# First version of a conditioned residual adapter: raw five-engine program with hand-written semaphores, block-diagonal batch pairs and three-way bf16 row spreading

A Trainium2 kernel in raw Bass, reviewed for correctness before it was run.

## The reference

~~~python
import numpy as np
import jax
import jax.numpy as jnp
def _softmax(x, axis=-1):
    return jax.nn.softmax(x, axis=axis)
def _gelu(x):
    return jax.nn.gelu(x, approximate=True)
def _silu(x):
    return jax.nn.silu(x)
def _sigmoid(x):
    return jax.nn.sigmoid(x)
def _layernorm(x, axis=-1, eps=1e-05):
    m = jnp.mean(x, axis=axis, keepdims=True)
    v = jnp.var(x, axis=axis, keepdims=True)
    return (x - m) / jnp.sqrt(v + eps)
def _scatter_add(tgt, idx, src, axis=0):
    return tgt.at[idx].add(src)
def _segment_sum(src, seg, n):
    return jax.ops.segment_sum(src, seg, n)
kernel_name = 'mk_cond_resid_d1_seqx_r4_3925ba'
def setup_inputs(seed: int=0):
    np.random.seed(seed)
    _w = jnp.asarray
    def _rec_inputs():
        import jax
        import jax.numpy as jnp
        _rk = jax.random.key(seed)
        x = -0.000125 + 0.9999 * jax.random.normal(jax.random.fold_in(_rk, 1), (64, 64, 256), jnp.float32)
        _lenS = 64 - jax.random.randint(jax.random.fold_in(_rk, 7), (64,), 0, max(1, 64 // 4) + 1, jnp.int32)
        _lenS2 = 64 - jax.random.randint(jax.random.fold_in(_rk, 8), (64,), 0, max(1, 64 // 4) + 1, jnp.int32)
        cond_512 = 0.0061147 + 1.02565 * jax.random.normal(jax.random.fold_in(_rk, 11), (64, 128), jnp.float32)
        return (x, cond_512)
    x, cond_512 = _rec_inputs()
    def _L0_cond_setup():
        import jax, jax.numpy as jnp
        import numpy as np
        B, S, D, H, C = (8, 1024, 256, 64, 128)
        INIT_RANGE = 0.01
        key = jax.random.key(seed)
        ks = jax.random.split(key, 6)
        return {'hidden_states': jax.random.normal(ks[0], (B, S, D), dtype=jnp.float32), 'conditions': jax.random.normal(ks[1], (B, C), dtype=jnp.float32), 'down_project': jax.random.normal(ks[2], (D, H), dtype=jnp.float32) * INIT_RANGE, 'down_gamma': jax.random.normal(ks[3], (C, H), dtype=jnp.float32), 'down_beta': jnp.zeros((C, H), dtype=jnp.float32), 'up_project': jax.random.normal(ks[4], (H, D), dtype=jnp.float32) * INIT_RANGE, 'up_gamma': jax.random.normal(ks[5], (C, D), dtype=jnp.float32), 'up_beta': jnp.zeros((C, D), dtype=jnp.float32)}
    _L0_cond_all = _L0_cond_setup()
    _L0_cond_in = {k: v for k, v in _L0_cond_all.items() if k in ('down_project', 'down_gamma', 'down_beta', 'up_project', 'up_gamma', 'up_beta')}
    del _L0_cond_all
    return {'x': x, 'cond_512': cond_512, 'L0_cond_down_project': _L0_cond_in['down_project'], 'L0_cond_down_gamma': _L0_cond_in['down_gamma'], 'L0_cond_down_beta': _L0_cond_in['down_beta'], 'L0_cond_up_project': _L0_cond_in['up_project'], 'L0_cond_up_gamma': _L0_cond_in['up_gamma'], 'L0_cond_up_beta': _L0_cond_in['up_beta']}
def reference(x, cond_512, L0_cond_down_project, L0_cond_down_gamma, L0_cond_down_beta, L0_cond_up_project, L0_cond_up_gamma, L0_cond_up_beta):
    import jax
    import jax.numpy as jnp
    def _L0_cond_ref(hidden_states, conditions, down_project, down_gamma, down_beta, up_project, up_gamma, up_beta):
        import jax, jax.numpy as jnp
        import numpy as np
        B, S, D, H, C = (8, 1024, 256, 64, 128)
        INIT_RANGE = 0.01
        dg = conditions @ down_gamma
        db = conditions @ down_beta
        ug = conditions @ up_gamma
        ub = conditions @ up_beta
        w_down = down_project[None, :, :] * dg[:, None, :] + db[:, None, :]
        down = jnp.einsum('bsd,bdh->bsh', hidden_states, w_down)
        act = jax.nn.relu(down)
        w_up = up_project[None, :, :] * ug[:, None, :] + ub[:, None, :]
        up = jnp.einsum('bsh,bhd->bsd', act, w_up)
        return up + hidden_states
    x = x + _L0_cond_ref(x, cond_512, L0_cond_down_project, L0_cond_down_gamma, L0_cond_down_beta, L0_cond_up_project, L0_cond_up_gamma, L0_cond_up_beta)
    return x
_drawn_inputs = setup_inputs
def setup_inputs(seed=0):
    import zlib
    import numpy as np
    out = dict(_drawn_inputs(seed))
    spreads = {'L0_cond_down_beta': (0.0, 0.1), 'L0_cond_up_beta': (0.0, 0.1)}
    factors = {'L0_cond_down_project': 2.7, 'L0_cond_down_gamma': 2.726, 'L0_cond_up_gamma': 2.7}
    for name, (base, spread) in spreads.items():
        noise = np.random.default_rng([zlib.crc32(name.encode()), seed]).standard_normal(out[name].shape)
        drawn = base * np.exp(spread * noise) if base else spread * noise
        out[name] = jnp.asarray(drawn.astype(out[name].dtype))
    for name, factor in factors.items():
        out[name] = (out[name] * factor).astype(out[name].dtype)
    return out
~~~

## The kernel

A first version; none has passed the check yet.

The kernel computes `2*x + up` for 64 batches, packing two batches of 64 rows into 128 partitions and processing four such pairs per group. The down projection is factored as `dg * (x @ down_project) + db * sum(x)`, so shared weights serve every batch. The per-batch up weights are built by splitting the conditioned rows into three bf16 parts and broadcasting them with a one-hot matmul. Groups are pipelined over PE, ACT, DVE and Pool with alternating buffers and explicit semaphores.

~~~python
from contextlib import ExitStack
import concourse.bass as bass
from concourse import mybir
F32 = mybir.dt.float32
BF16 = mybir.dt.bfloat16
ALU = mybir.AluOpType
ACT = mybir.ActivationFunctionType
P = 128
B, S, D = 64, 64, 256
H, C = 64, 128
J = P // S
NQ = B // J
T = 4
NG = NQ // T
DC = D // P
NT = T * S
PARTS = 3
BH = B // 2
QH = NQ // 2
def adapter_kernel(nc, x, cond, down_project, down_gamma, down_beta,
                   up_project, up_gamma, up_beta, out):
    x_groups = x.rearrange("(g i j) s d -> g (j s) i d", i=T, j=J)
    out_groups = out.rearrange("(g i j) s d -> g (j s) i d", i=T, j=J)
    with ExitStack() as ctx:
        def sbuf(name, shape, dt=F32):
            return ctx.enter_context(nc.sbuf_tensor(name, shape, dt))
        def bank(name, dt=F32):
            return ctx.enter_context(nc.psum_tensor(name, [P, 512], dt))
        def sem(name):
            return ctx.enter_context(nc.semaphore(name))
        x_sb = sbuf("x_sb", [P, NG, T, D])
        out_sb = sbuf("out_sb", [P, NG, T, D])
        cond_sb = sbuf("cond_sb", [B, C])
        up_cond = sbuf("up_cond", [C, 2, D])
        down_cond = sbuf("down_cond", [C, 2, J, H])
        dp_sb = sbuf("dp_sb", [P, DC, H])
        up_sb = sbuf("up_sb", [P, 2, D])
        ident = sbuf("ident", [P, P])
        ones = sbuf("ones", [P, H])
        onehot = sbuf("onehot", [PARTS * BH, BH], BF16)
        spread = sbuf("spread", [PARTS * BH, BH, H], BF16)
        condT = sbuf("condT", [C, B])
        condT3 = sbuf("condT3", [C, 2, PARTS, BH])
        parts = sbuf("parts", [PARTS * BH, 2, 2 * D], BF16)
        rest = sbuf("rest", [PARTS * BH, 2, 2 * D])
        coef = sbuf("coef", [P, NG, 2, T])
        xT = sbuf("xT", [P, 2, DC, T, J, S])
        scaled = sbuf("scaled", [P, 2, 2, T, S])
        down_sum = sbuf("down_sum", [P, 2, T, S])
        act = sbuf("act", [P, 2, T, P])
        w_mul = sbuf("w_mul", [P, NQ, D])
        w_add = sbuf("w_add", [P, NQ, D])
        w_up = sbuf("w_up", [P, NQ, D])
        xT_ps = [bank(f"xT_ps{c}") for c in range(DC)]
        down_ps = [bank(f"down_ps{n}") for n in range(2)]
        up_ps = [bank(f"up_ps{n}") for n in range(T // 2)]
        ug_ps = bank("ug_ps")
        ub_ps = bank("ub_ps")
        x_in = [sem(f"x_in{g}") for g in range(NG)]
        cond_in = sem("cond_in")
        up_cond_in = sem("up_cond_in")
        down_cond_in = sem("down_cond_in")
        dp_in = sem("dp_in")
        up_in = sem("up_in")
        out_done = sem("out_done")
        zeroed = sem("zeroed")
        consts_ready = sem("consts_ready")
        spread_ready = sem("spread_ready")
        condT_ps_ready = sem("condT_ps_ready")
        condT_ready = sem("condT_ready")
        coef_ps_ready = sem("coef_ps_ready")
        coef_ready = sem("coef_ready")
        rows_ps_ready = sem("rows_ps_ready")
        high_ready = sem("high_ready")
        rest_ready = sem("rest_ready")
        middle_ready = sem("middle_ready")
        rest2_ready = sem("rest2_ready")
        parts_ready = sem("parts_ready")
        xT_ps_ready = sem("xT_ps_ready")
        xT_ready = sem("xT_ready")
        ugb_ps_ready = sem("ugb_ps_ready")
        w_mul_ready = sem("w_mul_ready")
        w_add_ready = sem("w_add_ready")
        w_up_ready = sem("w_up_ready")
        down_ps_ready = sem("down_ps_ready")
        scaled_ready = sem("scaled_ready")
        down_ready = sem("down_ready")
        act_ready = sem("act_ready")
        up_ps_ready = sem("up_ps_ready")
        out_ready = sem("out_ready")
        block = ctx.enter_context(nc.Block())
        @block.sync
        def _(sp):
            sp.dma_start(x_sb[:, 0], x_groups[0]).then_inc(x_in[0], 16)
            sp.dma_start(dp_sb[:, :, :], down_project.rearrange("(c p) h -> p c h", p=P)).then_inc(dp_in, 16)
            for g in range(1, NG):
                sp.dma_start(x_sb[:, g], x_groups[g]).then_inc(x_in[g], 16)
            for g in range(NG):
                sp.wait_ge(out_ready, 2 * (g + 1))
                sp.dma_start(out_groups[g], out_sb[:, g]).then_inc(out_done, 16)
            sp.wait_ge(out_done, 16 * NG)
        @block.gpsimd
        def _(pool):
            nc.gpsimd.memset(ident[:, :], 0.0).then_inc(zeroed, 1)
            nc.gpsimd.memset(onehot[:, :], 0.0).then_inc(zeroed, 1)
            pool.wait_ge(zeroed, 1)
            nc.gpsimd.affine_select(out=ident[:, :], in_=ident[:, :], compare_op=ALU.not_equal, fill=1.0,
                                    base=0, pattern=[[-1, P]], channel_multiplier=1).then_inc(consts_ready, 1)
            for part in range(PARTS):
                pool.wait_ge(zeroed, 2 + part)
                select = nc.gpsimd.affine_select(out=onehot[:, :], in_=onehot[:, :], compare_op=ALU.not_equal,
                                                 fill=1.0, base=-BH * part, pattern=[[-1, BH]],
                                                 channel_multiplier=1)
                select.then_inc(zeroed if part < PARTS - 1 else consts_ready, 1)
            pool.wait_ge(consts_ready, 2)
            for k in range(4):
                cols = slice(k * BH // 4, (k + 1) * BH // 4)
                nc.gpsimd.tensor_copy(spread[:, cols, :], onehot[:, cols].unsqueeze(2).to_broadcast(
                    [PARTS * BH, BH // 4, H])).then_inc(spread_ready, 1)
                if k == 0:
                    nc.gpsimd.memset(ones[:, :], 1.0).then_inc(consts_ready, 1)
            nc.gpsimd.memset(act[:, :, :, :], 0.0).then_inc(consts_ready, 1)
            for n in range(NQ // 2):
                pool.wait_ge(w_mul_ready, n + 1)
                pool.wait_ge(w_add_ready, n + 1)
                nc.gpsimd.tensor_tensor(w_up[:, 2 * n:2 * n + 2, :], w_mul[:, 2 * n:2 * n + 2, :],
                                        w_add[:, 2 * n:2 * n + 2, :], ALU.add).then_inc(w_up_ready, 1)
        @block.scalar
        def _(act_e):
            act_e.dma_start(cond_sb[:, :], cond).then_inc(cond_in, 16)
            for k, src in enumerate((up_gamma, up_beta)):
                act_e.dma_start(up_cond[:, k, :], src).then_inc(up_cond_in, 16)
            for k, src in enumerate((down_gamma, down_beta)):
                for j in range(J):
                    act_e.dma_start(down_cond[:, k, j, :], src).then_inc(down_cond_in, 16)
            for k in range(2):
                for j in range(J):
                    act_e.dma_start(up_sb[j * H:(j + 1) * H, k, :], up_project).then_inc(up_in, 16)
            for n, rows in enumerate((ug_ps, ub_ps)):
                act_e.wait_ge(rows_ps_ready, n + 1)
                nc.scalar.activation(parts[:, n, :], rows[0:PARTS * BH, :], ACT.Copy).then_inc(high_ready, 1)
            def move_xT(g):
                for c in range(DC):
                    act_e.wait_ge(xT_ps_ready, DC * g + c + 1)
                    if c == 0 and g >= 2:
                        act_e.wait_ge(down_ps_ready, g - 1)
                    nc.scalar.activation(xT[:, g % 2, c].rearrange("p i j s -> p (i j s)"), xT_ps[c][:, :],
                                         ACT.Copy).then_inc(xT_ready, 1)
            def move_ub(n):
                act_e.wait_ge(ugb_ps_ready, n + 1)
                nc.scalar.activation(w_add[:, 2 * n:2 * n + 2, :].rearrange("p q d -> p (q d)"), ub_ps[:, :],
                                     ACT.Copy).then_inc(w_add_ready, 1)
            def relu(g):
                act_e.wait_ge(down_ready, g + 1)
                if g == 0:
                    act_e.wait_ge(consts_ready, 4)
                if g >= 2:
                    act_e.wait_ge(up_ps_ready, 2 * (g - 1))
                for j in range(J):
                    rows = slice(j * H, (j + 1) * H)
                    nc.scalar.activation(act[rows, g % 2, :, j * S:(j + 1) * S], down_sum[rows, g % 2],
                                         ACT.Relu).then_inc(act_ready, 1)
            for step in range(NG + 1):
                if step < NG:
                    move_xT(step)
                    move_ub(2 * step)
                if step >= 1:
                    relu(step - 1)
                if step < NG:
                    move_ub(2 * step + 1)
        @block.vector
        def _(dve):
            dve.wait_ge(condT_ps_ready, 1)
            nc.vector.tensor_copy(condT[:, :], xT_ps[0][:, 0:B]).then_inc(condT_ready, 1)
            dve.wait_ge(condT_ready, 1)
            halves = condT[:, :].rearrange("p (n b) -> p n b", b=BH)
            for part in range(PARTS):
                nc.vector.tensor_copy(condT3[:, :, part, :], halves).then_inc(condT_ready, 1)
            dve.wait_ge(coef_ps_ready, 1)
            for k in range(2):
                for j in range(J):
                    rows = slice(j * H, (j + 1) * H)
                    src = xT_ps[1][rows, k * B:(k + 1) * B].rearrange("p (g i j) -> p g i j", i=T, j=J)
                    nc.vector.tensor_copy(coef[rows, :, k, :], src[:, :, :, j]).then_inc(coef_ready, 1)
            mid, low = slice(BH, 2 * BH), slice(2 * BH, 3 * BH)
            for n, rows in enumerate((ug_ps, ub_ps)):
                dve.wait_ge(high_ready, n + 1)
                nc.vector.tensor_tensor(rest[:, n, :], rows[0:PARTS * BH, :], parts[:, n, :],
                                        ALU.subtract).then_inc(rest_ready, 1)
                dve.wait_ge(rest_ready, n + 1)
                nc.vector.tensor_copy(parts[low, n, :], rest[low, n, :]).then_inc(middle_ready, 1)
                nc.vector.tensor_copy(parts[mid, n, :], rest[mid, n, :]).then_inc(parts_ready, 1)
                dve.wait_ge(middle_ready, n + 1)
                nc.vector.tensor_tensor(rest[low, n, :], rest[low, n, :], parts[low, n, :],
                                        ALU.subtract).then_inc(rest2_ready, 1)
                dve.wait_ge(rest2_ready, n + 1)
                nc.vector.tensor_copy(parts[low, n, :], rest[low, n, :]).then_inc(parts_ready, 1)
            def multiply_w(n):
                dve.wait_ge(ugb_ps_ready, n + 1)
                if n == 0:
                    dve.wait_ge(up_in, 16 * 2 * J)
                nc.vector.tensor_tensor(w_mul[:, 2 * n:2 * n + 2, :].rearrange("p q d -> p (q d)"), ug_ps[:, :],
                                        up_sb[:, :, :].rearrange("p k d -> p (k d)"), ALU.mult).then_inc(w_mul_ready, 1)
            def add_x(g):
                for n in range(T // 2):
                    dve.wait_ge(up_ps_ready, 2 * g + n + 1)
                    tiles = slice(2 * n, 2 * n + 2)
                    nc.vector.scalar_tensor_tensor(
                        out=out_sb[:, g, tiles, :].rearrange("p i d -> p (i d)"),
                        in0=x_sb[:, g, tiles, :].rearrange("p i d -> p (i d)"), scalar=2.0,
                        in1=up_ps[n][:, :], op0=ALU.mult, op1=ALU.add).then_inc(out_ready, 1)
            def scale_down(g):
                dve.wait_ge(down_ps_ready, g + 1)
                if g >= 2:
                    dve.wait_ge(act_ready, J * (g - 1))
                factors = coef[:, g].rearrange("p k i -> p (k i)").unsqueeze(2).to_broadcast([P, 2 * T, S])
                nc.vector.tensor_tensor(scaled[:, g % 2].rearrange("p k i s -> p (k i) s"),
                                        down_ps[g % 2][:, :].rearrange("p (n s) -> p n s", s=S),
                                        factors, ALU.mult).then_inc(scaled_ready, 1)
                dve.wait_ge(scaled_ready, g + 1)
                nc.vector.tensor_tensor(down_sum[:, g % 2], scaled[:, g % 2, 0], scaled[:, g % 2, 1],
                                        ALU.add).then_inc(down_ready, 1)
            for step in range(NG + 2):
                if step < NG:
                    multiply_w(2 * step)
                if step >= 2:
                    add_x(step - 2)
                if step < NG:
                    multiply_w(2 * step + 1)
                    if step == 0:
                        dve.wait_ge(coef_ready, 2 * J)
                    scale_down(step)
        @block.tensor
        def _(pe):
            mm = nc.tensor.matmul
            pe.wait_ge(consts_ready, 1)
            pe.wait_ge(cond_in, 16)
            nc.tensor.transpose(xT_ps[0][:, 0:B], cond_sb[:, :], ident[0:B, 0:B]).then_inc(condT_ps_ready, 1)
            pe.wait_ge(condT_ready, 1)
            pe.wait_ge(down_cond_in, 16 * 2 * J)
            for k in range(2):
                last = mm(xT_ps[1][:, k * B:(k + 1) * B], down_cond[:, k].rearrange("p j h -> p (j h)"),
                          condT[:, :], start=True, stop=True)
            last.then_inc(coef_ps_ready, 1)
            pe.wait_ge(condT_ready, 1 + PARTS)
            pe.wait_ge(up_cond_in, 32)
            for n, rows in enumerate((ug_ps, ub_ps)):
                mm(rows[0:PARTS * BH, :], condT3[:, n].rearrange("p k b -> p (k b)"),
                   up_cond[:, :, :].rearrange("p k d -> p (k d)"), start=True, stop=True).then_inc(rows_ps_ready, 1)
            def transpose_x(g):
                pe.wait_ge(x_in[g], 16)
                for c in range(DC):
                    if g >= 1:
                        pe.wait_ge(xT_ready, DC * (g - 1) + c + 1)
                    elif c == 1:
                        pe.wait_ge(coef_ready, 2 * J)
                    for i in range(T):
                        last = nc.tensor.transpose(xT_ps[c][:, i * P:(i + 1) * P],
                                                   x_sb[:, g, i, c * P:(c + 1) * P], ident[:, :])
                    last.then_inc(xT_ps_ready, 1)
            def spread_rows(n):
                if n == 0:
                    pe.wait_ge(parts_ready, 4)
                else:
                    pe.wait_ge(w_mul_ready, n)
                    pe.wait_ge(w_add_ready, n)
                if 2 * n < QH:
                    pe.wait_ge(spread_ready, 2 * J * n * 4 // BH + 1)
                for q in (2 * n, 2 * n + 1):
                    first = J * (q % QH)
                    pick = spread[:, first:first + J, :].rearrange("p b h -> p (b h)")
                    for k, rows in enumerate((ug_ps, ub_ps)):
                        last = mm(rows[:, (q % 2) * D:(q % 2 + 1) * D], pick,
                                  parts[:, q // QH, k * D:(k + 1) * D], start=True, stop=True)
                last.then_inc(ugb_ps_ready, 1)
            def down(g):
                pe.wait_ge(xT_ready, DC * (g + 1))
                if g == 0:
                    pe.wait_ge(dp_in, 16)
                    pe.wait_ge(consts_ready, 3)
                if g >= 2:
                    pe.wait_ge(scaled_ready, g - 1)
                for cols, weights in ((slice(0, NT), [dp_sb[:, c, :] for c in range(DC)]),
                                      (slice(NT, 2 * NT), [ones[:, :]] * DC)):
                    for c in range(DC):
                        for j in range(J):
                            last = mm(down_ps[g % 2][j * H:(j + 1) * H, cols], weights[c],
                                      xT[:, g % 2, c, :, j, :], start=c == 0, stop=c == DC - 1)
                last.then_inc(down_ps_ready, 1)
            def up(g):
                pe.wait_ge(act_ready, J * (g + 1))
                for n in range(T // 2):
                    pe.wait_ge(w_up_ready, 2 * g + n + 1)
                    if g >= 1:
                        pe.wait_ge(out_ready, 2 * (g - 1) + n + 1)
                    for i in (2 * n, 2 * n + 1):
                        last = mm(up_ps[n][:, (i % 2) * D:(i % 2 + 1) * D], act[:, g % 2, i, :],
                                  w_up[:, T * g + i, :], start=True, stop=True)
                    last.then_inc(up_ps_ready, 1)
            for step in range(NG + 2):
                if step < NG:
                    transpose_x(step)
                    spread_rows(2 * step)
                if step >= 2:
                    up(step - 2)
                if step < NG:
                    spread_rows(2 * step + 1)
                    down(step)
_INS = ['x', 'cond_512', 'L0_cond_down_project', 'L0_cond_down_gamma', 'L0_cond_down_beta',
        'L0_cond_up_project', 'L0_cond_up_gamma', 'L0_cond_up_beta']
def kernel(**inputs):
    import numpy as _np
    import concourse.bacc as _bacc
    from concourse import mybir as _mybir
    from concourse.bass_utils import run_bass_kernel_spmd as _run
    nc = _bacc.Bacc("TRN2", target_bir_lowering=False, num_devices=1)
    arrays, args = {}, []
    for name in _INS:
        a = _np.ascontiguousarray(inputs[name])
        arrays[f"in_{name}"] = a
        args.append(nc.dram_tensor(f"in_{name}", a.shape, _mybir.dt.from_np(a.dtype), kind="ExternalInput").ap())
    args.append(nc.dram_tensor("out_0", (B, S, D), F32, kind="ExternalOutput").ap())
    adapter_kernel(nc, *args)
    r = _run(nc, [arrays], core_ids=[0])
    return r.results[0]["out_0"]
~~~

## The check

The check is the build for the chip, then a run in the instruction-level simulator with its race detector on. The run must end, and the outputs must be finite and agree with the reference within bounds. The ways it can end:

A. it passes
B. a data race: two accesses to the same memory (SBUF, PSUM or DRAM) that nothing orders, a PSUM bank conflict among them
C. a semaphore race: a wait that different increments can meet, or an increment or clear that is not ordered with a wait and can change what the wait sees
D. deadlock or hang: instructions wait on each other for ever, whether the build finds the cycle, the simulator stops, or the run times out
E. NaN or inf turns up in an output or on the way
F. wrong values: finite, but they differ from the reference by more than the check allows
G. a read of memory that was never written or still holds another tile's data, or an access out of bounds
H. the build refuses the kernel: no space, an operand or instruction that the hardware rules do not allow, or a check of the builder such as low-precision accumulation
I. the chip stops the program with an error

## The review, before the run

**Space.** The five large tensors (`x_sb`, `out_sb`, `w_mul`, `w_add`, `w_up`) take 32 KiB per partition each, 160 KiB together. The rest adds about 36 KiB, for a total near 196 KiB. The Trainium skill's SBUF page gives about 208 KiB usable on trn2. PSUM holds exactly eight one-bank tensors.

**PSUM reuse.**
- `xT_ps`: the first transposes follow the `condT_ready` wait for bank 0 and `coef_ready, 2 * J` (4 increments) for bank 1. Later groups wait for `xT_ready` at `DC * (g - 1) + c + 1`, which is ACT's copy of the same bank.
- `ug_ps`/`ub_ps`: `parts_ready, 4` follows both ACT reads and both DVE subtractions. Later trips wait for `w_mul_ready, n` and `w_add_ready, n`.
- `down_ps[g % 2]`: `scaled_ready, g - 1` is met by `scale_down(g-2)`.
- `up_ps[n]`: `out_ready, 2 * (g - 1) + n + 1` is the matching `add_x(g-1)`.

No two engines touch one bank unordered.

**SBUF reuse.**
- `xT` waits for `down_ps_ready, g - 1`.
- `act` waits for `up_ps_ready, 2 * (g - 1)`. Its off-diagonal zeros are ordered by `consts_ready, 4`.
- `down_sum` waits for `act_ready, J * (g - 1)`. That wait also orders `scaled`, because relu(g-2) follows the add that read it.
- The `rest`/`parts` chain on DVE has a wait at every read-after-write: `rest_ready`, `middle_ready`, `rest2_ready`. The high part written by ACT reaches PE through `high_ready` and then `parts_ready`.
- DVE reads `x_sb` without its own DMA wait, but PE waited for `x_in[g]` long before `up_ps_ready`.

**Semaphore counts.** The shared DMA counters are waited on only at their totals: `up_cond_in` 32, `down_cond_in` 64, `up_in` 64, `out_done` 128. `pool.wait_ge(zeroed, 1)` can see two memset increments in flight. Both are Pool's, and each core handles the first before the second, so the first completes first. `spread_ready` needs `n // 2 + 1`, and columns `4n..4n+3` do lie in chunk `n // 2`. Each compute counter has one incrementing engine.

**Deadlock.** At step s, PE's `spread_rows(2s)` needs ACT's `move_ub(2s-1)`. That sits behind `relu(s-2)`, which needs `down(s-2)`. `up(s-2)` needs `relu(s-2)` from ACT step s-1 and `add_x(s-3)` from DVE step s-1. `spread_rows(2s+1)` needs `multiply_w(2s)` and `move_ub(2s)`, both ahead of anything waiting for that step's later PE work. No cycle appears. The tails match: ACT runs to `relu(7)` at step 8, and PE and DVE to step 9.

**Written bits, the place deserving least trust.** In `down`, two groups are open at once in one bank: j=0 on partitions 0–63 and j=1 on 64–127. The PSUM page of the Trainium skill says a first matmul clears bits per bank and per 32-partition quadrant, so these groups are independent. The `ones` groups start only after the `dp_sb` groups have closed, so clearing the bits costs no data. The same call takes a three-dimensional `rhs` of 4×64 against a flat 256-column output at partition 64. Element counts agree and the column tile is 64-aligned.

**Layout and values.** Batch is `8g + 2i + j`, consistent between `coef`, `x_groups` and `first = J * (q % QH)`. Down columns run `(k i s)`, matching `factors`. The one-hot sum of high, middle and low restores about 24 bits, so `w_up` is close to fp32. `scalar=2.0` covers both residuals.

**Operand rules.** Every DVE op has at most one PSUM input. The one two-SBUF-input op off partition 0 uses `low` for both. Pool never touches PSUM. Partial-partition starts are 32 or 64. Every read cell is written first: `rows` is read only on 0–95 before the 128-row overwrite.

A 0.79, B 0.04, C 0.03, D 0.02, E 0.01, F 0.03, G 0.02, H 0.05, I 0.01

Forecast: A

## The result

The version passed the check.

## Why

The check found no race, no hang and no value outside its bounds. No run with a part left out is shown, so the reasons below come from the code, and every "slip" is not run.

**Single-buffered `ug_ps` and `ub_ps`.** PE refills both banks on each of 16 trips. DVE reads one and ACT the other. `pe.wait_ge(w_mul_ready, n)` and `pe.wait_ge(w_add_ready, n)` hold trip n until both readers of trip n-1 are done. The first refill waits on `pe.wait_ge(parts_ready, 4)`, which is two increments per half and follows both subtractions that read the banks. Dropping the `w_add_ready` wait would leave PE's write unordered with ACT's read of `ub_ps`.

**Two open groups in `down`.** The j = 0 and j = 1 groups are open together in one bank, but on partitions 0–63 and 64–127, so neither start clears the other's written-bits. The `ones` columns share the quadrants with the `dp_sb` columns, but their first matmul comes after those groups have closed. Had the `cols` loop stood inside the `c` loop, the `ones` start would have cleared the open groups' bits. The second `dp_sb` matmul would then have overwritten the first, losing half of the contraction.

**Alternating buffers.**
- `act`: ACT waits `up_ps_ready, 2 * (g - 1)`. At g = 2 the value is 2, which is both tile pairs of group 0.
- `down_sum` and `scaled`: `dve.wait_ge(act_ready, J * (g - 1))` is 2 at g = 2, which is both ReLU halves of group 0. Those halves had themselves waited for the add that read `scaled`.
- `down_ps`: `pe.wait_ge(scaled_ready, g - 1)` covers the read of two groups before.
- `xT`: ACT waits `down_ps_ready, g - 1` before the first chunk, and the second chunk follows it in ACT's order.

**Same-engine dependences.** DVE waits on its own results: `dve.wait_ge(scaled_ready, g + 1)` before the add, `dve.wait_ge(coef_ready, 2 * J)` before the first use of `coef`, and `rest_ready`, `middle_ready` and `rest2_ready` along the split. Pool does the same with `zeroed` at 2, 3 and 4 around the in-place `onehot` selects.

**Progress.** In ACT's order, `move_ub(2 * step)` precedes `relu(step - 1)`. In PE's order, `spread_rows(2 * step + 1)` precedes `down(step)`. PE's spread therefore depends on an ACT move that does not stand behind this step's `down`. Had ACT issued the ReLU of the same step ahead of `move_ub(2 * step)`, that ReLU would need `down(step)`. PE's `down(step)` stands behind a spread that needs the held move, so both would wait for ever.

**Values.** The rows are rounded to bf16, and the remainder is taken against the stored rounding, so each later part carries what the earlier one lost. Rows 0–31, 32–63 and 64–95 hold the high, middle and low parts. The three ones in each column of `onehot` sum them. Batch `8g + 2i + j` is used alike in `x_groups`, `coef` and `first = J * (q % QH)`.

**Room.** SBUF use is near 196 KiB per partition, all eight PSUM banks are used, and 39 semaphores are declared.

The evidence does not settle how much value margin remained, whether two bf16 parts would have been enough, or which waits could be removed without a failure.

## On a chip

No run on a chip is shown. The two open groups in `down` rest on written-bits that the Trainium skill's PSUM page reports as measured per bank and 32-partition quadrant on trn2, so that place has support. How exactly the fp32 matmuls, the fp32 transposes and ScalarE's Copy carry their values on silicon is settled by nothing shown, and neither is the speed.

## The review in hindsight

The forecast was right. The deciding step was naming the written-bits in `down` as the weakest place and then closing it with partition numbers: two groups on 0–63 and 64–127, with "The `ones` groups start only after the `dp_sb` groups have closed". The deadlock paragraph was also decisive, because it traced the waits of `spread_rows` and `up` on ACT and DVE back to named steps instead of relying on the pipeline's look.

The coverage has small gaps. "The `rest`/`parts` chain on DVE has a wait at every read-after-write" is correct, but the same question was not answered for `scaled` into `down_sum`, for `coef`, or for `condT` into `condT3`. The code closes them with `dve.wait_ge(scaled_ready, g + 1)`, `dve.wait_ge(coef_ready, 2 * J)` and `dve.wait_ge(condT_ready, 1)`. The in-place `onehot` selects on Pool, ordered by `pool.wait_ge(zeroed, 2 + part)`, were not walked; the one Pool wait discussed there, `pool.wait_ge(zeroed, 1)`, guards the `ident` select. The semaphores were not counted either. None of these hid a fault.

## What to carry to other kernels

When matmul groups share a PSUM bank, write down the partitions and columns of each start and check that no start falls in a quadrant where another group is still open. Where a buffer alternates, put numbers into the reuse wait at the first trip that reuses it, and check that the count covers every reader. In hand-synchronised code, look for a wait on an engine's own results as carefully as for waits between engines: a VectorE read that directly follows VectorE's own write of the same data can be stale without one. For progress, list each engine's order within one step and make sure no wait needs work that stands behind the waiter's own next output.
